# Per-tile segment sums for the last two edge groups: one-hot windows, weighted rows, PE accumulation and the kernel tail

A Trainium2 kernel in raw Bass, reviewed for correctness before it was run.

## The reference

~~~python
import numpy as np
import jax
import jax.numpy as jnp
def _softmax(x, axis=-1):
    return jax.nn.softmax(x, axis=axis)
def _gelu(x):
    return jax.nn.gelu(x, approximate=True)
def _silu(x):
    return jax.nn.silu(x)
def _sigmoid(x):
    return jax.nn.sigmoid(x)
def _layernorm(x, axis=-1, eps=1e-05):
    m = jnp.mean(x, axis=axis, keepdims=True)
    v = jnp.var(x, axis=axis, keepdims=True)
    return (x - m) / jnp.sqrt(v + eps)
def _scatter_add(tgt, idx, src, axis=0):
    return tgt.at[idx].add(src)
def _segment_sum(src, seg, n):
    return jax.ops.segment_sum(src, seg, n)
kernel_name = 'mk_gnn_preln_d1_gnn_r8_afa90a'
def setup_inputs(seed: int=0):
    np.random.seed(seed)
    _w = jnp.asarray
    def _rec_inputs():
        import jax
        import jax.numpy as jnp
        _gk = jax.random.key(seed)
        x = -0.0005121 + 1.001 * jax.random.normal(jax.random.fold_in(_gk, 1), (6250, 64), jnp.float32)
        _s = jax.random.randint(jax.random.fold_in(_gk, 2), (100000,), 0, 6250, jnp.int32)
        _d = jax.random.randint(jax.random.fold_in(_gk, 3), (100000,), 0, 6250, jnp.int32)
        _loop = jnp.arange(6250, dtype=jnp.int32)
        src = jnp.concatenate([_s, _d, _loop])
        dst = jnp.concatenate([_d, _s, _loop])
        _o = jnp.argsort(dst, stable=True)
        src = src[_o]
        dst = dst[_o]
        edge_attr_32 = -9.77346e-05 + 0.999888 * jax.random.normal(jax.random.fold_in(_gk, 12), (206250, 32), jnp.float32)
        return (x, src, dst, edge_attr_32)
    x, src, dst, edge_attr_32 = _rec_inputs()
    def _L0_gnn_setup():
        import jax, jax.numpy as jnp
        import numpy as np
        N_NODES = 6250
        N_EDGES = 200000
        NODE_DIM = 64
        EDGE_DIM = 32
        UNITS = 64
        def _glorot(key, shape):
            fan_in, fan_out = (shape[0], shape[1])
            lim = jnp.sqrt(6.0 / (fan_in + fan_out))
            return jax.random.uniform(key, shape, jnp.float32, -lim, lim)
        key = jax.random.key(seed)
        ks = jax.random.split(key, 16)
        msg_in = 2 * NODE_DIM + EDGE_DIM
        upd_in = NODE_DIM + UNITS
        return {'node_features': jax.random.normal(ks[0], (N_NODES, NODE_DIM), jnp.float32), 'edge_features': jax.random.normal(ks[1], (N_EDGES, EDGE_DIM), jnp.float32), 'senders': jax.random.randint(ks[2], (N_EDGES,), 0, N_NODES, jnp.int32), 'receivers': jnp.sort(jax.random.randint(ks[3], (N_EDGES,), 0, N_NODES, jnp.int32)), 'W1': _glorot(ks[4], (msg_in, UNITS)), 'b1': jnp.zeros((UNITS,), jnp.float32), 'W2': _glorot(ks[5], (UNITS, UNITS)), 'b2': jnp.zeros((UNITS,), jnp.float32), 'Wa1': _glorot(ks[6], (msg_in, UNITS)), 'ba1': jnp.zeros((UNITS,), jnp.float32), 'Wa2': _glorot(ks[7], (UNITS, 1)), 'ba2': jnp.zeros((1,), jnp.float32), 'Wu1': _glorot(ks[8], (upd_in, UNITS)), 'bu1': jnp.zeros((UNITS,), jnp.float32), 'Wu2': _glorot(ks[9], (UNITS, UNITS)), 'bu2': jnp.zeros((UNITS,), jnp.float32)}
    _L0_gnn_all = _L0_gnn_setup()
    _L0_gnn_in = {k: v for k, v in _L0_gnn_all.items() if k in ('W1', 'b1', 'W2', 'b2', 'Wa1', 'ba1', 'Wa2', 'ba2', 'Wu1', 'bu1', 'Wu2', 'bu2')}
    del _L0_gnn_all
    return {'x': x, 'src': src, 'dst': dst, 'edge_attr_32': edge_attr_32, 'L0_gnn_W1': _L0_gnn_in['W1'], 'L0_gnn_b1': _L0_gnn_in['b1'], 'L0_gnn_W2': _L0_gnn_in['W2'], 'L0_gnn_b2': _L0_gnn_in['b2'], 'L0_gnn_Wa1': _L0_gnn_in['Wa1'], 'L0_gnn_ba1': _L0_gnn_in['ba1'], 'L0_gnn_Wa2': _L0_gnn_in['Wa2'], 'L0_gnn_ba2': _L0_gnn_in['ba2'], 'L0_gnn_Wu1': _L0_gnn_in['Wu1'], 'L0_gnn_bu1': _L0_gnn_in['bu1'], 'L0_gnn_Wu2': _L0_gnn_in['Wu2'], 'L0_gnn_bu2': _L0_gnn_in['bu2']}
def reference(x, src, dst, edge_attr_32, L0_gnn_W1, L0_gnn_b1, L0_gnn_W2, L0_gnn_b2, L0_gnn_Wa1, L0_gnn_ba1, L0_gnn_Wa2, L0_gnn_ba2, L0_gnn_Wu1, L0_gnn_bu1, L0_gnn_Wu2, L0_gnn_bu2):
    import jax
    import jax.numpy as jnp
    def _L0_gnn_ref(node_features, edge_features, senders, receivers, W1, b1, W2, b2, Wa1, ba1, Wa2, ba2, Wu1, bu1, Wu2, bu2):
        import jax, jax.numpy as jnp
        import numpy as np
        N_NODES = 6250
        N_EDGES = 200000
        NODE_DIM = 64
        EDGE_DIM = 32
        UNITS = 64
        def _glorot(key, shape):
            fan_in, fan_out = (shape[0], shape[1])
            lim = jnp.sqrt(6.0 / (fan_in + fan_out))
            return jax.random.uniform(key, shape, jnp.float32, -lim, lim)
        act = jax.nn.swish
        msg_in = jnp.concatenate([node_features[senders], node_features[receivers], edge_features], axis=-1)
        messages = act(msg_in @ W1 + b1) @ W2 + b2
        att_logits = act(msg_in @ Wa1 + ba1) @ Wa2 + ba2
        att = jax.nn.softmax(att_logits, axis=0)
        messages = messages * att
        aggregated = jax.ops.segment_sum(messages, receivers, num_segments=node_features.shape[0])
        upd_in = jnp.concatenate([node_features, aggregated], axis=-1)
        return act(upd_in @ Wu1 + bu1) @ Wu2 + bu2
    h = jnp.maximum(_layernorm(x, axis=-1), 0.0)
    x = x + _L0_gnn_ref(h, edge_attr_32, src, dst, L0_gnn_W1, L0_gnn_b1, L0_gnn_W2, L0_gnn_b2, L0_gnn_Wa1, L0_gnn_ba1, L0_gnn_Wa2, L0_gnn_ba2, L0_gnn_Wu1, L0_gnn_bu1, L0_gnn_Wu2, L0_gnn_bu2)
    return x
_drawn_inputs = setup_inputs
def setup_inputs(seed=0):
    import zlib
    import numpy as np
    out = dict(_drawn_inputs(seed))
    spreads = {'L0_gnn_b1': (0.0, 2.0),
     'L0_gnn_b2': (0.0, 2.0),
     'L0_gnn_ba1': (0.0, 0.8),
     'L0_gnn_bu1': (0.0, 0.1),
     'L0_gnn_bu2': (0.0, 0.1)}
    factors = {'edge_attr_32': 8.0,
     'L0_gnn_W1': 8.0,
     'L0_gnn_W2': 8.0,
     'L0_gnn_Wa1': 8.0,
     'L0_gnn_Wa2': 8.0}
    for name, (base, spread) in spreads.items():
        noise = np.random.default_rng([zlib.crc32(name.encode()), seed]).standard_normal(out[name].shape)
        drawn = base * np.exp(spread * noise) if base else spread * noise
        out[name] = jnp.asarray(drawn.astype(out[name].dtype))
    for name, factor in factors.items():
        out[name] = (out[name] * factor).astype(out[name].dtype)
    return out
~~~

## The kernel before

This version passed the check below.

Parts that the change does not touch are left out, as marked.

~~~python
import concourse.bass as bass
from concourse import mybir
from contextlib import ExitStack
N_EDGES = 206250
EDGE_TILES = 20
F32 = mybir.dt.float32
I32 = mybir.dt.int32
ALU = mybir.AluOpType
ACT = mybir.ActivationFunctionType
AX = mybir.AxisListType
def build(nc, x, src, dst, dst_row, efT, W1, b1, W2, b2, Wa1, ba1, Wa2, ba2, Wu1, bu1, Wu2, bu2, out):
    N, D = x.shape
    DE, C = efT.shape
    U = W2.shape[0]
    E = N_EDGES
    P = 128
    H2 = 2 * U
    U1 = U + 1
    TG = EDGE_TILES
    GE = TG * P
    NG = -(-C // GE)
    LAST = NG - 1
    TQ = 4
    NQ = TG // TQ
    TL = (C - LAST * GE) // P
    DUP = C - E
    WIN = P - DE
    NT = -(-N // P)
    NP = NT * P
    LT = N - (NT - 1) * P
    NBT = 4
    NB = NT // NBT
    NPAIR = (NT + 1) // 2
    UT = 8
    UB = NT // UT
    RING = 6
    RUNS = 2
    SEGS = 2 * RUNS
    ACT_ODD = 6
# ... lines 40 to 42 left out
    PIECES = [(0, 4 * NBT), (4 * NBT, 8 * NBT), (8 * NBT, NT)]
    EPS = 1e-5
    LOW = -3.0e38
    p_tab = nc.dram_tensor("p_tab", (N, H2), F32).ap()
    q_tab = nc.dram_tensor("q_tab", (N, H2), F32).ap()
    ctx = ExitStack()
    with ctx:
        def sb(name, shape, dt=F32):
            return ctx.enter_context(nc.sbuf_tensor(name, shape, dt))
        def sem(name):
            return ctx.enter_context(nc.semaphore(name))
# ... lines 54 to 85 left out
        zp = sb("zp", [P, 1])
        w2T = sb("w2T", [U, U1])
        ww = sb("ww", [U1, U])
        wws = sb("wws", [U1, U])
        bad1 = sb("bad1", [1, 4])
        flag = sb("flag", [1, 1], I32)
        src_all = sb("src_all", [P, C // P], I32)
        src_i = sb("src_i", [P, TG], I32)
        dst_g = sb("dst_g", [P, TG], I32)
        dst_b = sb("dst_b", [WIN, TG * P], I32)
        rel = sb("rel", [P, C // P])
        rel_g = sb("rel_g", [P, 2, TG])
        q_win = sb("q_win", [P, 2, H2])
        p_rows = sb("p_rows", [P, 2, TG * H2])
        first_run = sb("first_run", [P, C // P])
        hot = sb("hot", [P, SEGS * WIN])
        run_sum = sb("run_sum", [P, SEGS, U1])
        comb = sb("comb", [P, 2, TG * P])
        s2 = sb("s2", [P, 2, TG, 2 * U1])
        prod = sb("prod", [P, 3 * TQ, U])
        lg = sb("lg", [P, TG])
        lgb = sb("lgb", [P, 4 * TG])
        qmax = sb("qmax", [32, 1])
        qmaxB = sb("qmaxB", [32, 32])
        top = sb("top", [32, 1])
        pmax = sb("pmax", [P, 1])
        gmax = sb("gmax", [1, 1])
        neg_max = sb("neg_max", [P, NG])
        fade = sb("fade", [P, 2])
        vs = sb("vs", [P, 2, TG * U1])
        acc = sb("acc", [U1, NP])
# ... lines 117 to 129 left out
        bank = [ctx.enter_context(nc.psum_tensor(f"bank{i}", [P, 512], F32)) for i in range(8)]
# ... lines 131 to 189 left out
        def by_act(b):
            return 2 * max(0, min(b + 1, ACT_ODD)) + max(0, b + 1 - ACT_ODD)
        def by_dve(b):
            return max(0, min(b + 1, NB) - ACT_ODD)
        def written_before(i):
            return 16 * (i // RING)
        def rows_stored(eng, fills):
            for k in range(RING):
                eng.wait_ge(row_st[k], 16 * len(range(k, fills, RING)))
        def is_last(g):
            return isinstance(g, int) and g == LAST
        def following(g):
            return tuple(g + k if not isinstance(g, int) or g + k <= LAST else None for k in (1, 2))
        def tiles(g):
            return TL if is_last(g) else TG
        def runs(t, g):
            return t[:, g * TG:g * TG + tiles(g)].rearrange("p (r t) -> p r t", r=RUNS)
        def per(a, g, n):
            return (g - a) * (n // 2) + n
        def halves(t):
            return t.rearrange("p (t h u) -> p t h u", t=TQ, h=2)
        def silu_rows(a, q):
            return s2[:, a, q * TQ:(q + 1) * TQ, :].rearrange("p t (h u) -> p t h u", h=2)[:, :, :, 0:U]
        def load_window(eng, g, a):
            node = eng.value_load(base_i[0:1, bass.ds(g, 1)], min_val=0, max_val=N - WIN)
            eng.dma_start(q_win[0:WIN, a, :], q_tab[bass.ds(node, WIN), :]).then_inc(win_ld[a], 16)
        def load_ef(eng, g, a, s):
            T = tiles(g)
            eng.dma_start(comb[WIN:P, a, 0:T * P], efT[:, bass.ds(g * GE, T * P)]).then_inc(s, 16)
        def load_dst_b(eng, g):
            T = tiles(g)
            eng.dma_start(dst_b[:, 0:T * P], dst_row[:, bass.ds(g * GE, T * P)].broadcast_to([WIN, T * P])).then_inc(dst_b_ld, 16)
        x_t = x[0:(NT - 1) * P, :].rearrange("(t p) d -> p t d", p=P)
        p_t = p_tab[0:(NT - 1) * P, :].rearrange("(t p) d -> p t d", p=P)
        q_t = q_tab[0:(NT - 1) * P, :].rearrange("(t p) d -> p t d", p=P)
        out_t = out[0:(NT - 1) * P, :].rearrange("(t p) d -> p t d", p=P)
        WS = 16 * (2 * 2 + 4 + 2 + 3 + 1 + 4)
        block = ctx.enter_context(nc.Block())
        @block.sync
        def _(sp):
            for h in (0, 2):
                t0, t1 = PIECES[h][0], min(PIECES[h][1], NT - 1)
                sp.dma_start(x_sb[:, t0:t1, :], x_t[:, t0:t1, :]).then_inc(x_ld[h], 16)
            sp.wait_ge(zeroed, 1)
            sp.dma_start(x_sb[0:LT, NT - 1, :], x[(NT - 1) * P:N, :]).then_inc(x_ld[2], 16)
# ... lines 235 to 241 left out
            for a in range(2):
                sp.dma_start(q_win[WIN:P, a, 0:U], W1[2 * D:2 * D + DE, :]).then_inc(w_ld2, 16)
                sp.dma_start(q_win[WIN:P, a, U:H2], Wa1[2 * D:2 * D + DE, :]).then_inc(w_ld2, 16)
            sp.dma_start(wa2[:], Wa2.rearrange("a b -> b a").broadcast_to([P, U])).then_inc(w_ld2, 16)
            sp.dma_start(ba2c[:], ba2[None, :].broadcast_to([P, 1])).then_inc(w_ld2, 16)
            sp.dma_start(w2e[0:U, :], W2).then_inc(w_ld2, 16)
            sp.dma_start(w2e[U:U1, :], b2[None, :]).then_inc(w_ld2, 16)
            for j in range(2):
                half = slice(j * D, (j + 1) * D)
                sp.dma_start(bu1c[half, :], bu1[:, None]).then_inc(w_ld2, 16)
            sp.dma_start(b_q[:, 0:U], b1[None, :].broadcast_to([P, U])).then_inc(w_ld2, 16)
            sp.dma_start(b_q[:, U:H2], ba1[None, :].broadcast_to([P, U])).then_inc(w_ld2, 16)
            sp.dma_start(bu2b[:], bu2[None, :].broadcast_to([P, D])).then_inc(w_ld2, 16)
            sp.dma_start(wu1a[:], Wu1[D:D + U, :]).then_inc(w_ld2, 16)
            sp.wait_ge(blank, 3)
# ... lines 257 to 353 left out
        def _(act):
# ... lines 355 to 394 left out
            HALF = [(0, 2 * TQ * P), (2 * TQ * P, TG * P)]
# ... lines 396 to 447 left out
            with act.If(misfit == 1):
                def group_any(g):
# ... lines 450 to 452 left out
                    act.wait_ge(g_negm, g + 1)
                    nc.scalar.activation(ps_w[:, 0:tiles(g)], lgb[:, 0:tiles(g)], ACT.Exp, bias=neg_max[:, 1:2]).then_inc(g_w, 1)
                    nc.scalar.activation(fade[:, 0:1], neg_max[:, 0:1], ACT.Exp, scale=-1.0, bias=neg_max[:, 1:2]).then_inc(g_w, 1)
                group_any(0)
# ... lines 457 to 465 left out
        def _(pe):
            pe.wait_ge(ident_ok, 1)
            pe.wait_ge(w_ld, 128)
            def transpose_rows(b):
                pe.wait_ge(hn_ok, min(b // NBT, 2) + 1)
                wait(pe, h_ok, b - 1)
                for k in range((tiles_of(b) + 1) // 2):
                    pair = xc[:, 4 * b + 2 * k:4 * b + 2 * k + 2, :].rearrange("p t d -> p (t d)")
                    last = nc.tensor.transpose(ps_hT[b % 2][:, k * P:(k + 1) * P], pair, ident[:])
                last.then_inc(hT_done, 1)
            def table_rows(b, w, done):
                for t in range(tiles_of(b)):
                    k, half = t // 2, slice(t % 2 * D, (t % 2 + 1) * D)
                    last = nc.tensor.matmul(ps_p[b % 2][t % 2][:, k * H2:(k + 1) * H2], hP[half, (2 * b + k) * P:(2 * b + k + 1) * P], w[half, :],
                                            start=True, stop=True)
                last.then_inc(done, 1)
            transpose_rows(0)
            for b in range(NB + 1):
# ... lines 484 to 489 left out
                if b == 9:
                    pe.wait_ge(base_ok, 1)
                    nc.tensor.matmul(ps_small[:, 0:NG], ones[0:1, :], base_f[:], start=True, stop=True).then_inc(baseB_done, 1)
            for b in range(NB + 1):
                if b == 0:
# ... lines 495 to 499 left out
            pe.wait_ge(baseB_ok, 1)
            nc.tensor.transpose(ps_ww[0:U, 0:U1], w2e[:], ident[0:U1, 0:U1]).then_inc(ww_done, 1)
            pe.wait_ge(ww_ok, 1)
            nc.tensor.matmul(ps_ww[0:U1, 0:U], w2T[:], wu1a[:], start=True, stop=True).then_inc(ww_done, 1)
            pe.wait_ge(ww_ok, 2)
            pe.wait_ge(q_ok, NB + 1)
            def zmm(g, a, q):
                if q == 0:
                    pe.wait_ge(ef_ld[a], per(a, g, 16))
                    pe.wait_ge(win_ld[a], per(a, g, 16))
                wait(pe, silu_ok, (g - 1) * NQ + q + 1)
                if q in (0, 2):
                    pe.wait_ge(comb_ok, 2 * g + 1 + q // 2)
                for t in range(q * TQ, (q + 1) * TQ):
                    last = nc.tensor.matmul(ps_z[q][:, (t % TQ) * H2:(t % TQ + 1) * H2], comb[:, a, t * P:(t + 1) * P], q_win[:, a, :],
                                            start=True, stop=True)
                last.then_inc(z_done, 1)
            def sums(g):
                pe.wait_ge(hot_ok, g + 1)
                wait(pe, acc_ok, g)
                pe.wait_ge(run_ok, 2 * g + 2)
                if g == 1:
                    pe.wait_ge(bad_ok, 1)
                    nc.tensor.transpose(ps_part[0:1, P:2 * P], bad[:, 2:3], ident[:])
                run_sums()
            def run_sums():
                for i in range(SEGS):
                    last = nc.tensor.matmul(ps_part[0:U1, 0:WIN], run_sum[:, i, :], hot[:, i * WIN:(i + 1) * WIN], start=(i == 0), stop=(i == SEGS - 1))
                last.then_inc(part_done, 1)
            def group(g, a):
                nxt = following(g)[0]
                late = not (isinstance(g, int) and g == 0)
                quarters = range(tiles(nxt) // TQ) if nxt is not None else []
                for q in [q for q in (0,) if q in quarters]:
                    zmm(nxt, 1 - a, q)
                for q in [q for q in (1, 2) if q in quarters]:
                    zmm(nxt, 1 - a, q)
                if late:
                    sums(g - 1)
                for q in [q for q in (3, 4) if q in quarters]:
                    zmm(nxt, 1 - a, q)
            def own_part(b):
                n = (units(b) + 1) // 2 * P
                wait(pe, su_ok, b - 5)
                nc.tensor.matmul(ps_u[b][0:rows_of(b), 0:n], wu1d[:, 0:rows_of(b)], hP[:, b * UT // 2 * P:b * UT // 2 * P + n], start=True, stop=False)
            for q in range(NQ):
                zmm(0, 0, q)
            groups(pe, group)
            pe.wait_ge(silu_ok, (LAST - 1) * NQ + 5)
            own_part(0)
            own_part(1)
            pe.wait_ge(silu_ok, LAST * NQ + TL // TQ)
            for b in range(2, 5):
                own_part(b)
            pe.wait_ge(zp_ok, 1)
            nc.tensor.matmul(ps_zall, ones[:], zp[:], start=True, stop=True).then_inc(zall_done, 1)
            sums(LAST)
            pe.wait_ge(flag_ok, 1)
            misfit = pe.value_load(flag[0:1, 0:1], min_val=0, max_val=1)
            with pe.If(misfit == 1):
                def group_any(g):
                    pe.wait_ge(g_ld, (g + 1) * 48)
                    T = tiles(g)
                    for q in range(T // TQ):
                        wait(pe, g_th, g * NQ + q - 1)
                        pe.sem_inc(turn, 1)
                        for t in range(q * TQ, (q + 1) * TQ):
                            last = nc.tensor.matmul(ps_z[q % 2][:, (t % TQ) * H2:(t % TQ + 1) * H2], comb[WIN:P, 0, t * P:(t + 1) * P], q_win[WIN:P, 0, :],
                                                    start=True, stop=True)
                        last.then_inc(g_z, 1)
                    pe.wait_ge(g_pmax, g + 1)
                    nc.tensor.transpose(ps_small[0:1, 0:P], pmax[:], ident[:]).then_inc(g_maxT, 1)
                    pe.wait_ge(g_gmax, g + 1)
                    nc.tensor.matmul(ps_small[:, 0:1], ones[0:1, :], gmax[:], start=True, stop=True).then_inc(g_maxB, 1)
                    pe.wait_ge(g_v, g + 1)
                    def tile_sums(i):
                        pe.wait_ge(g_hot, i + 1)
                        for t in range(T):
                            last = nc.tensor.matmul(ps_part[0:U1, 0:P], v[:, t, :], hot_g[:, t, :], start=(t == 0), stop=(t == T - 1))
                        last.then_inc(g_part, 1)
                    pe.sem_inc(turn, 1)
                    with pe.Fori(0, NT) as i:
# ... lines 582 to 586 left out
                pe.wait_ge(g_zp, 1)
                nc.tensor.matmul(ps_zall, ones[:], zp[:], start=True, stop=True).then_inc(g_zall, 1)
                own_part(2)
                own_part(3)
                pe.wait_ge(g_scale, 1)
            pe.wait_ge(scale_ok, 1)
            def aggregate(b):
                n = (units(b) + 1) // 2
                pe.wait_ge(scaled_ok, b + 1)
                for j in range(min(2, units(b))):
                    cols = acc[:, b * UT * P:(b * UT + units(b)) * P].rearrange("p (t n) -> p t n", n=P)[:, j::2, :]
                    last = nc.tensor.matmul(ps_u[b][j * U:(j + 1) * U, 0:n * P].rearrange("p (t n) -> p t n", n=P), wws[:], cols,
                                            start=False, stop=True)
                last.then_inc(u_done, 1)
            def new_rows(b):
                pe.wait_ge(su_ok, b + 1)
                wait(pe, y_ok, b - 1)
                for k in range((units(b) + 1) // 2):
                    n = D * min(2, units(b) - 2 * k)
                    last = nc.tensor.matmul(ps_y[b % 2][:, k * P:k * P + n], su[0:n, b % 2, k * P:(k + 1) * P], wu2d[0:n, 0:n], start=True, stop=True)
                last.then_inc(y_done, 1)
            own_part(5)
            for b in range(UB + 1):
# ... lines 610 to 616 left out
        def _(dve):
# ... lines 618 to 623 left out
            def centre(h):
                ts, big = slice(*PIECES[h]), [P, PIECES[h][1] - PIECES[h][0], D]
                dve.wait_ge(x_ld[h], 32 if h == 2 else 16)
                chain(nc.vector.tensor_reduce(stat[:, 0, ts], x_sb[:, ts, :], AX.X, ALU.add))
                chain(nc.vector.tensor_scalar(stat[:, 1, ts], stat[:, 0, ts], 1.0 / D, None, ALU.mult))
                nc.vector.tensor_tensor(xc[:, ts, :], x_sb[:, ts, :], stat[:, 1, ts].unsqueeze(2).broadcast_to(big), ALU.subtract).then_inc(xc_ok, 1)
            def variance(h):
                ts = slice(*PIECES[h])
                dve.wait_ge(sq_ok, h + 1)
                chain(nc.vector.tensor_reduce(stat[:, 2, ts], sq[:, ts, :], AX.X, ALU.add))
                nc.vector.tensor_scalar(var[:, ts], stat[:, 2, ts], 1.0 / D, EPS, ALU.mult, ALU.add).then_inc(var_ok, 1)
            def inverse_root(count, a, b):
                ts = slice(a, b)
# ... lines 637 to 642 left out
            def normalise(h):
                ts, big = slice(*PIECES[h]), [P, PIECES[h][1] - PIECES[h][0], D]
                nc.vector.tensor_tensor(xc[:, ts, :], xc[:, ts, :], scale[:, ts].unsqueeze(2).broadcast_to(big), ALU.mult).then_inc(hn_ok, 1)
            def take_p(b):
                dve.wait_ge(p_done, b + 1)
                wait(dve, row_st[b % RING], written_before(b))
                nc.vector.tensor_copy(rows[:, b % RING, 1::2, :], ps_p[b % 2][1][:, 0:2 * H2].rearrange("p (k u) -> p k u", u=H2)).then_inc(p_dve, 1)
            def take_q(b):
# ... lines 651 to 653 left out
                for j in range(min(2, tiles_of(b))):
                    n = (tiles_of(b) + 1) // 2
                    last = nc.vector.tensor_tensor(rows[:, i % RING, j:tiles_of(b):2, :], ps_p[b % 2][j][:, 0:n * H2].rearrange("p (k u) -> p k u", u=H2),
                                                   b_q[:].unsqueeze(1).broadcast_to([P, n, H2]), ALU.add)
                last.then_inc(q_ok, 1)
            centre(0)
            centre(1)
# ... lines 661 to 676 left out
            dve.wait_ge(const_ok, 4)
            nc.vector.tensor_scalar(row_of[:], ps_small[:, 0:NG], -1.0, row_no[:], ALU.mult, ALU.add).then_inc(row_ok, 1)
            nc.vector.tensor_copy(base[:], ps_small[:, 0:NG]).then_inc(baseB_ok, 1)
            dve.wait_ge(w_ld2, WS)
# ... lines 681 to 684 left out
            CG = LAST * TG
            nc.vector.tensor_tensor(rel[:, 0:CG].rearrange("p (g t) -> p g t", t=TG), dst_i[:, 0:CG].rearrange("p (g t) -> p g t", t=TG),
                                    base[:, 0:LAST].unsqueeze(2).broadcast_to([P, LAST, TG]), ALU.subtract).then_inc(rel_ok, 1)
            nc.vector.tensor_scalar(rel[:, CG:CG + TL], dst_i[:, CG:CG + TL], base[:, LAST:NG], None, ALU.subtract).then_inc(rel_ok, 1)
            dve.wait_ge(ww_done, 1)
            nc.vector.tensor_copy(w2T[:], ps_ww[0:U, 0:U1]).then_inc(ww_ok, 1)
# ... lines 691 to 698 left out
            def worst_fit():
# ... lines 700 to 705 left out
                chain(nc.vector.scalar_tensor_tensor(bad[:, 2:3], bad[:, 1:2], -1.0, bad[:, 0:1], ALU.mult, ALU.max))
                for lo, hi, n in ((0, LAST * TG, TG // RUNS), (LAST * TG, C // P, TL // RUNS)):
                    of_run = rel[:, lo:hi].rearrange("p (r t) -> p r t", t=n)
                    for keep, end in ((first_run, 0), (fits, n - 1)):
                        nc.vector.tensor_tensor(keep[:, lo:hi].rearrange("p (r t) -> p r t", t=n), of_run,
                                                of_run[:, :, end:end + 1].broadcast_to([P, (hi - lo) // n, n]), ALU.is_equal).then_inc(run_fit, 1)
                dve.wait_ge(run_fit, 4)
                chain(nc.vector.tensor_tensor(fits[:], fits[:], first_run[:], ALU.max))
                chain(nc.vector.tensor_reduce(bad[:, 0:1], fits[:], AX.X, ALU.min))
                chain(nc.vector.tensor_scalar(bad[:, 0:1], bad[:, 0:1], -1.0, 1.0, ALU.mult, ALU.add))
                nc.vector.tensor_tensor(bad[:, 2:3], bad[:, 2:3], bad[:, 0:1], ALU.max).then_inc(bad_ok, 1)
            def set_flag():
                dve.wait_ge(misfit_ok, 1)
                chain(nc.vector.tensor_tensor(bad1[:, 2:3], bad1[:, 1:2], bad1[:, 0:1], ALU.max))
                nc.vector.tensor_scalar(flag[:], bad1[:, 2:3], 0.0, None, ALU.is_gt).then_inc(flag_ok, 1)
            def one_hots(g):
                n = tiles(g) // RUNS
                nc.vector.tensor_tensor(hot[:].rearrange("p (r k n) -> p r k n", r=RUNS, k=2),
                                        iota_c[:, 0:WIN].unsqueeze(1).unsqueeze(1).broadcast_to([P, RUNS, 2, WIN]),
                                        runs(rel, g)[:, :, 0::n - 1].unsqueeze(3).broadcast_to([P, RUNS, 2, WIN]), ALU.is_equal).then_inc(hot_ok, 1)
            def set_ref(g, node):
                nc.vector.tensor_scalar(ref[:, bass.ds(node, WIN)], ones[0:U1, 0:WIN], neg_max[0:U1, bass.ds(g, 1)], -1.0, ALU.mult, ALU.mult).then_inc(ref_ok, 1)
            def base_node(g):
                return dve.value_load(base_i[0:1, bass.ds(g, 1)], min_val=0, max_val=N - WIN)
            def add_part(g, a, node=None):
                node = base_node(g) if node is None else node
                dve.wait_ge(part_done, g + 1)
                if g == 1:
                    nc.vector.tensor_reduce(bad1[:, 1:2], ps_part[0:1, P:2 * P], AX.X, ALU.max).then_inc(misfit_ok, 1)
                    set_flag()
                win = acc[:, bass.ds(node, WIN)]
                nc.vector.scalar_tensor_tensor(win, win, fade[0:U1, a:a + 1], ps_part[0:U1, 0:WIN], ALU.mult, ALU.add).then_inc(acc_ok, 1)
                set_ref(g, node)
                nc.vector.scalar_tensor_tensor(zp[:], zp[:], fade[:, a:a + 1], wsum[:, a:a + 1], ALU.mult, ALU.add).then_inc(ref_ok, 1)
            def logits(a, q0, q1, silu_sem, silu_count, s_sem, base_count):
                t0, t1 = q0 * TQ, q1 * TQ
                att = s2[:, a, t0:t1, U1:U1 + U]
                dve.wait_ge(silu_sem, silu_count)
                wait(dve, s_sem, base_count)
                nc.vector.tensor_tensor(prod[:, 0:t1 - t0], att, wa2c.unsqueeze(1).broadcast_to([P, t1 - t0, U]), ALU.mult).then_inc(s_sem, 1)
                dve.wait_ge(s_sem, base_count + 1)
                nc.vector.tensor_reduce(lg[:, t0:t1], prod[:, 0:t1 - t0], AX.X, ALU.add).then_inc(s_sem, 1)
            def weigh(T, a, ab):
                nc.vector.tensor_reduce(wsum[:, a:a + 1], ps_w[:, 0:T], AX.X, ALU.add)
                return nc.vector.tensor_tensor(v[:, 0:T, :], s2[:, ab, 0:T, 0:U1], ps_w[:, 0:T].unsqueeze(2).broadcast_to([P, T, U1]), ALU.mult)
            def segment_sums(g, a):
                T = tiles(g)
                n = T // RUNS
                here = slice(g * TG, g * TG + T)
                weighed = [vs[:, k, 0:T * U1].rearrange("p (r u t) -> p r u t", r=RUNS, u=U1) for k in range(2)]
                nc.vector.tensor_tensor(w_run[:, 0, 0:T], ps_w[:, 0:T], first_run[:, here], ALU.mult).then_inc(w_run_ok, 1)
                nc.vector.scalar_tensor_tensor(w_run[:, 1, 0:T], first_run[:, here], 0.5, ps_w[:, 0:T], ALU.is_lt, ALU.mult).then_inc(w_run_ok, 1)
                for k in range(2):
                    dve.wait_ge(w_run_ok, 2 * g + 1 + k)
                    nc.vector.tensor_tensor(weighed[k].rearrange("p r u t -> p r t u"), s2[:, a, 0:T, 0:U1].rearrange("p (r t) u -> p r t u", r=RUNS),
                                            w_run[:, k, 0:T].rearrange("p (r t) -> p r t", r=RUNS).unsqueeze(3).broadcast_to([P, RUNS, n, U1]), ALU.mult).then_inc(v_ok, 1)
                for k in range(2):
                    dve.wait_ge(v_ok, 2 * g + 1 + k)
                    nc.vector.tensor_reduce(run_sum[:, k::2, :], weighed[k], AX.X, ALU.add).then_inc(run_ok, 1)
            def add_rows(g, a, q):
                dve.wait_ge(z_done, g * NQ + q + 1)
                dve.wait_ge(gath[a][q], per(a, g, 16 * TQ))
                n = 0
                if q == 3:
                    n = H2
                    nc.vector.tensor_tensor(ps_z[q][:, 0:n], ps_z[q][:, 0:n], p_rows[:, a, q * 512:q * 512 + n], ALU.add).then_inc(tile_ok, 1)
                nc.vector.tensor_tensor(ps_z[q][:, n:], ps_z[q][:, n:], p_rows[:, a, q * 512 + n:(q + 1) * 512], ALU.add).then_inc(z_ok, 1)
            def biased(g):
                T = tiles(g)
                dve.wait_ge(s_ok, (g + 1) * 4)
                nc.vector.tensor_scalar(lgb[:, 0:T], lg[:, 0:T], ba2c[:], None, ALU.add).then_inc(lg_ok, 1)
                for k in range(1, 4):
                    lanes = slice(32 * k, 32 * (k + 1))
                    nc.vector.tensor_scalar(lgb[0:32, k * T:(k + 1) * T], lg[lanes, 0:T], ba2c[lanes, :], None, ALU.add).then_inc(lg_ok, 1)
            def lane_max(g):
                T = tiles(g)
                dve.wait_ge(lg_ok, 4 * (g + 1))
                nc.vector.tensor_reduce(qmax[:], lgb[0:32, 0:4 * T], AX.X, ALU.max).then_inc(qmax_ok, 1)
            def spread_max(g):
                dve.wait_ge(qmax_ok, g + 1)
                nc.vector.transpose(qmaxB[:], qmax[:].broadcast_to([32, 32])).then_inc(qmaxB_ok, 1)
                dve.wait_ge(qmaxB_ok, g + 1)
                nc.vector.tensor_reduce(top[:], qmaxB[:], AX.X, ALU.max).then_inc(top_ok, 1)
            def running_max(g):
                dve.wait_ge(top_ok, g + 1)
                wait(dve, negm_ok, 4 * g)
                for k in range(4):
                    nm = neg_max[32 * k:32 * (k + 1), bass.ds(g, 1)]
                    if g == 0:
                        nc.vector.tensor_scalar(nm, top[:], -1.0, None, ALU.mult).then_inc(negm_ok, 1)
                    else:
                        nc.vector.scalar_tensor_tensor(nm, top[:], -1.0, neg_max[0:32, bass.ds(g - 1, 1)], ALU.mult, ALU.min).then_inc(negm_ok, 1)
            def weighted(g, a):
                T = tiles(g)
                dve.wait_ge(w_ok, 2 * g + 2)
                nc.vector.tensor_reduce(wsum[:, a:a + 1], ps_w[:, 0:T], AX.X, ALU.add)
                segment_sums(g, a)
            def group(g, a):
                late = g > 0
                add_rows(g, a, 0)
                if late:
                    logits(1 - a, 2, NQ, silu_ok, g * NQ, s_ok, g * 4 - 2)
                add_rows(g, a, 1)
                if late:
                    biased(g - 1)
                add_rows(g, a, 2)
                if late:
                    lane_max(g - 1)
                    spread_max(g - 1)
                    running_max(g - 1)
                logits(a, 0, 2, silu_ok, g * NQ + 2, s_ok, g * 4)
                if g < LAST - 1:
                    add_rows(g, a, 3)
                    add_rows(g, a, 4)
                if g > 1:
                    add_part(g - 2, a)
                if late:
                    one_hots(g - 1)
                    weighted(g - 1, 1 - a)
                if g == LAST - 1:
                    add_rows(g, a, 3)
                    add_rows(g, a, 4)
            def last_group(g, a):
                Q = TL // TQ
                nodes = base_node(LAST - 1), base_node(LAST)
                add_rows(g, a, 0)
                logits(1 - a, 2, NQ, silu_ok, g * NQ, s_ok, g * 4 - 2)
                biased(g - 1)
                lane_max(g - 1)
                spread_max(g - 1)
                running_max(g - 1)
                add_part(g - 2, a)
                one_hots(g - 1)
                weighted(g - 1, 1 - a)
                add_rows(g, a, 1)
                logits(a, 0, 2, silu_ok, g * NQ + 2, s_ok, g * 4)
                add_rows(g, a, 2)
                logits(a, 2, Q, silu_ok, g * NQ + Q, s_ok, g * 4 + 2)
                biased(g)
                lane_max(g)
                return nodes
            def total_weight(zall_done, zall_ok, rz_ok, scale_ok):
                dve.wait_ge(zall_done, 1)
                nc.vector.tensor_copy(zall[:], ps_zall).then_inc(zall_ok, 1)
                dve.wait_ge(zall_ok, 1)
                nc.vector.reciprocal(rz[:], zall[:]).then_inc(rz_ok, 1)
                dve.wait_ge(rz_ok, 1)
                nc.vector.tensor_scalar(wws[:], ww[:], rz[0:U1, :], None, ALU.mult).then_inc(scale_ok, 1)
            for g in range(LAST):
                group(g, g % 2)
                if g == 0:
                    worst_fit()
                if g == 2:
                    nc.vector.tensor_tensor(x_sb[:], x_sb[:], bu2c.unsqueeze(1).broadcast_to([P, NT, D]), ALU.add).then_inc(x_ok, 1)
            node_before, node = last_group(LAST, 0)
            spread_max(LAST)
            running_max(LAST)
            dve.wait_ge(negm_ok, 4 * NG)
            nc.vector.tensor_copy(last_neg[:], neg_max[:, LAST:NG]).then_inc(low_ok, 1)
            add_part(LAST - 1, 1, node_before)
            one_hots(LAST)
            dve.wait_ge(ref_ok, 2 * LAST)
            set_ref(LAST, node)
            dve.wait_ge(w_ok, 2 * NG)
            nc.vector.tensor_tensor(ps_w[:, 0:TL], ps_w[:, 0:TL], mask[:], ALU.mult).then_inc(wm_ok, 1)
            dve.wait_ge(wm_ok, 1)
            nc.vector.tensor_reduce(wsum[:, 0:1], ps_w[:, 0:TL], AX.X, ALU.add).then_inc(ws_ok, 1)
            dve.wait_ge(ws_ok, 1)
            nc.vector.scalar_tensor_tensor(zp[:], zp[:], fade[:, 0:1], wsum[:, 0:1], ALU.mult, ALU.add).then_inc(zp_ok, 1)
            segment_sums(LAST, 0)
            total_weight(zall_done, zall_ok, rz_ok, scale_ok)
            misfit = dve.value_load(flag[0:1, 0:1], min_val=0, max_val=1)
            with dve.If(misfit == 1):
                nc.vector.memset(acc[:], 0.0).then_inc(g_acc0, 1)
                nc.vector.memset(neg_max[:, 0:1], -LOW).then_inc(g_acc0, 1)
                nc.vector.memset(zp[:], 0.0).then_inc(g_acc0, 1)
                dve.wait_ge(g_acc0, 3)
                dve.wait_ge(g_step, 1)
                def group_any(g):
                    nc.vector.memset(bad[:, 0:1], 0.0).then_inc(g_start, 1)
                    k = [0]
                    per_group = NQ + 6
                    T = tiles(g)
                    def link(ins):
                        k[0] += 1
# ... lines 891 to 893 left out
                    for q in range(T // TQ):
                        dve.wait_ge(g_z, g * NQ + q + 1)
                        link(nc.vector.tensor_tensor(ps_z[q % 2][:], ps_z[q % 2][:], p_rows[:, 0, q * 512:(q + 1) * 512], ALU.add))
                        nc.vector.tensor_tensor(ps_z[q % 2][:], ps_z[q % 2][:], p_rows[:, 1, q * 512:(q + 1) * 512], ALU.add).then_inc(g_zok, 1)
                        logits(0, q, q + 1, g_th, g * NQ + q + 1, g_silu, (g * NQ + q) * 2)
                    dve.wait_ge(g_silu, (g * NQ + T // TQ) * 2)
                    link(nc.vector.tensor_scalar(lgb[:, 0:T], lg[:, 0:T], ba2c[:], None, ALU.add))
                    nc.vector.tensor_reduce(pmax[:], lgb[:, 0:T], AX.X, ALU.max).then_inc(g_pmax, 1)
                    dve.wait_ge(g_maxT, g + 1)
                    nc.vector.tensor_reduce(gmax[:], ps_small[0:1, 0:P], AX.X, ALU.max).then_inc(g_gmax, 1)
                    dve.wait_ge(g_maxB, g + 1)
                    nc.vector.scalar_tensor_tensor(neg_max[:, 1:2], ps_small[:, 0:1], -1.0, neg_max[:, 0:1], ALU.mult, ALU.min).then_inc(g_negm, 1)
                    dve.wait_ge(g_w, 2 * g + 2)
                    link(nc.vector.tensor_copy(neg_max[:, 0:1], neg_max[:, 1:2]))
                    if is_last(g):
                        link(nc.vector.tensor_tensor(ps_w[:, 0:T], ps_w[:, 0:T], mask[:], ALU.mult))
                    weigh(T, 0, 0).then_inc(g_v, 1)
                    dve.wait_ge(g_v, g + 1)
                    link(nc.vector.scalar_tensor_tensor(zp[:], zp[:], fade[:, 0:1], wsum[:, 0:1], ALU.mult, ALU.add))
# ... lines 913 to 917 left out
                    def tile_sums(i, count):
                        nc.vector.tensor_scalar(rel_g[:, 1, 0:T], rel_g[:, 0, 0:T], tile0[:, bass.ds(i, 1)], None, ALU.subtract).then_inc(g_rel, 1)
                        dve.wait_ge(g_rel, count + 1)
                        nc.vector.tensor_tensor(hot_g[:, 0:T, :], iota_c.unsqueeze(1).broadcast_to([P, T, P]),
                                                rel_g[:, 1, 0:T].unsqueeze(2).broadcast_to([P, T, P]), ALU.is_equal).then_inc(g_hot, 1)
                        dve.wait_ge(g_part, count + 1)
                        cols = acc[:, bass.ds(i * P, P)]
                        nc.vector.tensor_tensor(cols, cols, ps_part[0:U1, 0:P], ALU.add).then_inc(g_acc, 1)
                        dve.wait_ge(g_acc, count + 1)
                    dve.sem_inc(turn, 1)
# ... lines 928 to 937 left out
                nc.vector.memset(fade[:, 0:1], 1.0).then_inc(g_acc0, 1)
                nc.vector.memset(ps_part[0:U1, 0:WIN], 0.0).then_inc(g_acc0, 1)
                dve.wait_ge(g_acc0, 6)
            dve.wait_ge(part_done, NG)
            win = acc[:, bass.ds(node, WIN)]
            nc.vector.scalar_tensor_tensor(win, win, fade[0:U1, 0:1], ps_part[0:U1, 0:WIN], ALU.mult, ALU.add).then_inc(acc_ok, 1)
            dve.wait_ge(acc_ok, NG)
            def rescale(b):
                c = slice(b * UT * P, (b * UT + units(b)) * P)
                dve.wait_ge(refx_ok, b + 1)
                nc.vector.tensor_tensor(acc[:, c], acc[:, c], ref[:, c], ALU.mult).then_inc(scaled_ok, 1)
            def whole_y(b):
                n = units(b)
                dve.wait_ge(y_done, b + 1)
                wait(dve, out_st[b % 2], 8 * (b - b % 2))
                nc.vector.tensor_tensor(y[:, b % 2, 0:n, :], ps_y[b % 2][:, 0:n * D].rearrange("p (t d) -> p t d", t=n),
                                        x_sb[:, b * UT:b * UT + n, :], ALU.add).then_inc(y_ok, 1)
            dve.wait_ge(x_ok, 1)
            rescale(0)
# ... lines 957 to 961 left out
_INS = ["x"] + ["L0_gnn_" + n for n in ("W1", "b1", "W2", "b2", "Wa1", "ba1", "Wa2", "ba2", "Wu1", "bu1", "Wu2", "bu2")]
def kernel(**inputs):
# ... lines 964 to 966 left out
    P = 128
    GE = EDGE_TILES * P
# ... lines 969 to 983 left out
    for name in ["x", "src", "dst", "dst_row", "efT"] + _INS[1:]:
        a = np.ascontiguousarray(laid[name])
        arrays[name] = a
        args.append(nc.dram_tensor(name, a.shape, mybir.dt.from_np(a.dtype), kind="ExternalInput").ap())
    args.append(nc.dram_tensor("out", inputs["x"].shape, F32, kind="ExternalOutput").ap())
# ... lines 989 to 992 left out
~~~

## The change

For the last two edge groups the kernel drops the two-run split, with its weight masks, weighted copies and run reductions, and sums each tile on the tensor engine instead. DVE builds one one-hot window per tile into an enlarged `hot` and writes the weighted rows once into `v`. PE then accumulates one product per tile into `ps_part`. For the final group the one-hots are built in halves, and the total-weight product sits between the tile products, to shorten the tail on DVE.

~~~diff
--- before.py
+++ after.py
@@ -97,9 +97,9 @@
         rel_g = sb("rel_g", [P, 2, TG])
         q_win = sb("q_win", [P, 2, H2])
         p_rows = sb("p_rows", [P, 2, TG * H2])
         first_run = sb("first_run", [P, C // P])
-        hot = sb("hot", [P, SEGS * WIN])
+        hot = sb("hot", [P, TG * WIN])
         run_sum = sb("run_sum", [P, SEGS, U1])
         comb = sb("comb", [P, 2, TG * P])
         s2 = sb("s2", [P, 2, TG, 2 * U1])
         prod = sb("prod", [P, 3 * TQ, U])
@@ -201,8 +201,14 @@
         def following(g):
             return tuple(g + k if not isinstance(g, int) or g + k <= LAST else None for k in (1, 2))
         def tiles(g):
             return TL if is_last(g) else TG
+        def by_tile(g):
+            return g >= LAST - 1
+        def products(g):
+            return tiles(g) if by_tile(g) else SEGS
+        def hots_ready(g):
+            return g + 1 + max(0, g + 2 - LAST)
         def runs(t, g):
             return t[:, g * TG:g * TG + tiles(g)].rearrange("p (r t) -> p r t", r=RUNS)
         def per(a, g, n):
             return (g - a) * (n // 2) + n
@@ -514,18 +520,21 @@
                     last = nc.tensor.matmul(ps_z[q][:, (t % TQ) * H2:(t % TQ + 1) * H2], comb[:, a, t * P:(t + 1) * P], q_win[:, a, :],
                                             start=True, stop=True)
                 last.then_inc(z_done, 1)
             def sums(g):
-                pe.wait_ge(hot_ok, g + 1)
+                pe.wait_ge(hot_ok, hots_ready(g))
                 wait(pe, acc_ok, g)
-                pe.wait_ge(run_ok, 2 * g + 2)
+                if by_tile(g):
+                    pe.wait_ge(v_ok, LAST - 1 + g)
+                else:
+                    pe.wait_ge(run_ok, 2 * g + 2)
                 if g == 1:
                     pe.wait_ge(bad_ok, 1)
                     nc.tensor.transpose(ps_part[0:1, P:2 * P], bad[:, 2:3], ident[:])
-                run_sums()
-            def run_sums():
-                for i in range(SEGS):
-                    last = nc.tensor.matmul(ps_part[0:U1, 0:WIN], run_sum[:, i, :], hot[:, i * WIN:(i + 1) * WIN], start=(i == 0), stop=(i == SEGS - 1))
+                n = products(g)
+                for i in range(n):
+                    what = v[:, i, :] if by_tile(g) else run_sum[:, i, :]
+                    last = nc.tensor.matmul(ps_part[0:U1, 0:WIN], what, hot[:, i * WIN:(i + 1) * WIN], start=(i == 0), stop=(i == n - 1))
                 last.then_inc(part_done, 1)
             def group(g, a):
                 nxt = following(g)[0]
                 late = not (isinstance(g, int) and g == 0)
@@ -550,11 +559,18 @@
             own_part(1)
             pe.wait_ge(silu_ok, LAST * NQ + TL // TQ)
             for b in range(2, 5):
                 own_part(b)
-            pe.wait_ge(zp_ok, 1)
-            nc.tensor.matmul(ps_zall, ones[:], zp[:], start=True, stop=True).then_inc(zall_done, 1)
-            sums(LAST)
+            pe.wait_ge(acc_ok, LAST)
+            pe.wait_ge(v_ok, 2 * LAST - 1)
+            for t in range(TL):
+                if t in (0, TL // 2):
+                    pe.wait_ge(hot_ok, hots_ready(LAST) - 1 + 2 * t // TL)
+                if t == TL // 2 + 2:
+                    pe.wait_ge(zp_ok, 1)
+                    nc.tensor.matmul(ps_zall, ones[:], zp[:], start=True, stop=True).then_inc(zall_done, 1)
+                last = nc.tensor.matmul(ps_part[0:U1, 0:WIN], v[:, t, :], hot[:, t * WIN:(t + 1) * WIN], start=(t == 0), stop=(t == TL - 1))
+            last.then_inc(part_done, 1)
             pe.wait_ge(flag_ok, 1)
             misfit = pe.value_load(flag[0:1, 0:1], min_val=0, max_val=1)
             with pe.If(misfit == 1):
                 def group_any(g):
@@ -717,11 +733,17 @@
             def set_flag():
                 dve.wait_ge(misfit_ok, 1)
                 chain(nc.vector.tensor_tensor(bad1[:, 2:3], bad1[:, 1:2], bad1[:, 0:1], ALU.max))
                 nc.vector.tensor_scalar(flag[:], bad1[:, 2:3], 0.0, None, ALU.is_gt).then_inc(flag_ok, 1)
-            def one_hots(g):
+            def tile_hots(g, k):
+                T = tiles(g)
+                t0, n = k * (T // 2), T // 2
+                nc.vector.tensor_tensor(hot[:, t0 * WIN:(t0 + n) * WIN].rearrange("p (t n) -> p t n", t=n),
+                                        iota_c[:, 0:WIN].unsqueeze(1).broadcast_to([P, n, WIN]),
+                                        rel[:, g * TG + t0:g * TG + t0 + n].unsqueeze(2).broadcast_to([P, n, WIN]), ALU.is_equal).then_inc(hot_ok, 1)
+            def run_hots(g):
                 n = tiles(g) // RUNS
-                nc.vector.tensor_tensor(hot[:].rearrange("p (r k n) -> p r k n", r=RUNS, k=2),
+                nc.vector.tensor_tensor(hot[:, 0:SEGS * WIN].rearrange("p (r k n) -> p r k n", r=RUNS, k=2),
                                         iota_c[:, 0:WIN].unsqueeze(1).unsqueeze(1).broadcast_to([P, RUNS, 2, WIN]),
                                         runs(rel, g)[:, :, 0::n - 1].unsqueeze(3).broadcast_to([P, RUNS, 2, WIN]), ALU.is_equal).then_inc(hot_ok, 1)
             def set_ref(g, node):
                 nc.vector.tensor_scalar(ref[:, bass.ds(node, WIN)], ones[0:U1, 0:WIN], neg_max[0:U1, bass.ds(g, 1)], -1.0, ALU.mult, ALU.mult).then_inc(ref_ok, 1)
@@ -797,10 +819,13 @@
                         nc.vector.scalar_tensor_tensor(nm, top[:], -1.0, neg_max[0:32, bass.ds(g - 1, 1)], ALU.mult, ALU.min).then_inc(negm_ok, 1)
             def weighted(g, a):
                 T = tiles(g)
                 dve.wait_ge(w_ok, 2 * g + 2)
-                nc.vector.tensor_reduce(wsum[:, a:a + 1], ps_w[:, 0:T], AX.X, ALU.add)
-                segment_sums(g, a)
+                if by_tile(g):
+                    weigh(T, a, a).then_inc(v_ok, 1)
+                else:
+                    nc.vector.tensor_reduce(wsum[:, a:a + 1], ps_w[:, 0:T], AX.X, ALU.add)
+                    segment_sums(g, a)
             def group(g, a):
                 late = g > 0
                 add_rows(g, a, 0)
                 if late:
@@ -819,9 +844,9 @@
                     add_rows(g, a, 4)
                 if g > 1:
                     add_part(g - 2, a)
                 if late:
-                    one_hots(g - 1)
+                    run_hots(g - 1)
                     weighted(g - 1, 1 - a)
                 if g == LAST - 1:
                     add_rows(g, a, 3)
                     add_rows(g, a, 4)
@@ -834,9 +859,10 @@
                 lane_max(g - 1)
                 spread_max(g - 1)
                 running_max(g - 1)
                 add_part(g - 2, a)
-                one_hots(g - 1)
+                tile_hots(g - 1, 0)
+                tile_hots(g - 1, 1)
                 weighted(g - 1, 1 - a)
                 add_rows(g, a, 1)
                 logits(a, 0, 2, silu_ok, g * NQ + 2, s_ok, g * 4)
                 add_rows(g, a, 2)
@@ -862,18 +888,19 @@
             running_max(LAST)
             dve.wait_ge(negm_ok, 4 * NG)
             nc.vector.tensor_copy(last_neg[:], neg_max[:, LAST:NG]).then_inc(low_ok, 1)
             add_part(LAST - 1, 1, node_before)
-            one_hots(LAST)
+            tile_hots(LAST, 0)
             dve.wait_ge(ref_ok, 2 * LAST)
             set_ref(LAST, node)
             dve.wait_ge(w_ok, 2 * NG)
             nc.vector.tensor_tensor(ps_w[:, 0:TL], ps_w[:, 0:TL], mask[:], ALU.mult).then_inc(wm_ok, 1)
             dve.wait_ge(wm_ok, 1)
+            nc.vector.tensor_tensor(v[:, 0:TL, :], s2[:, 0, 0:TL, 0:U1], ps_w[:, 0:TL].unsqueeze(2).broadcast_to([P, TL, U1]), ALU.mult).then_inc(v_ok, 1)
+            tile_hots(LAST, 1)
             nc.vector.tensor_reduce(wsum[:, 0:1], ps_w[:, 0:TL], AX.X, ALU.add).then_inc(ws_ok, 1)
             dve.wait_ge(ws_ok, 1)
             nc.vector.scalar_tensor_tensor(zp[:], zp[:], fade[:, 0:1], wsum[:, 0:1], ALU.mult, ALU.add).then_inc(zp_ok, 1)
-            segment_sums(LAST, 0)
             total_weight(zall_done, zall_ok, rz_ok, scale_ok)
             misfit = dve.value_load(flag[0:1, 0:1], min_val=0, max_val=1)
             with dve.If(misfit == 1):
                 nc.vector.memset(acc[:], 0.0).then_inc(g_acc0, 1)
~~~

## The check

The check is the build for the chip, then a run in the instruction-level simulator with its race detector on. The run must end, and the outputs must be finite and agree with the reference within bounds. The ways it can end:

A. it passes
B. a data race: two accesses to the same memory (SBUF, PSUM or DRAM) that nothing orders, a PSUM bank conflict among them
C. a semaphore race: a wait that different increments can meet, or an increment or clear that is not ordered with a wait and can change what the wait sees
D. deadlock or hang: instructions wait on each other for ever, whether the build finds the cycle, the simulator stops, or the run times out
E. NaN or inf turns up in an output or on the way
F. wrong values: finite, but they differ from the reference by more than the check allows
G. a read of memory that was never written or still holds another tile's data, or an access out of bounds
H. the build refuses the kernel: no space, an operand or instruction that the hardware rules do not allow, or a check of the builder such as low-precision accumulation
I. the chip stops the program with an error

## The review, before the run

Constants: E = 206250 and groups of 20 tiles give NG = 81, LAST = 80, TL = 12 and WIN = 96. `by_tile` holds for groups 79 and 80.

**`v`, written by DVE and read by PE (highest risk).** Before the change PE read `run_sum` behind `run_ok`. Now it reads `v` behind `v_ok`, so the count has to be exact.
- `segment_sums` increments `v_ok` twice per group. Its own wait, `dve.wait_ge(v_ok, 2 * g + 1 + k)`, confirms this.
- It still runs for groups 0 to 78, which is 79 groups, so `v_ok` is 158 before group 79 is weighed.
- `weigh(T, a, a).then_inc(v_ok, 1)` for group 79 makes it 159. The write of `v` for group 80 makes it 160.
- `sums(79)` waits with `pe.wait_ge(v_ok, LAST - 1 + g)`, that is 80 - 1 + 79 = 158. Group 78 already met that value.
- The tail waits with `pe.wait_ge(v_ok, 2 * LAST - 1)`, that is 159. Group 79 already met that value.

Both waits are one short; the right values are `LAST + g` and `2 * LAST`.

Nothing else in `sums(79)` covers the gap. `hot_ok >= 81` comes from `tile_hots(79, 1)` and `acc_ok >= 79` from `add_part(78)`. In `last_group` both precede `weighted(g - 1, 1 - a)`. DVE then still waits for `w_ok`, reduces `wsum` and only then writes `v`. PE is free to start its 20 products on the old contents while DVE overwrites them.

In the tail, `acc_ok >= 80` and `hot_ok >= 82` both come before the write of `v` for group 80. Tiles 0 to 5 are therefore unordered with it. Tiles 6 to 11 are covered indirectly, because `tile_hots(LAST, 1)` follows the write in DVE order.

The old bytes are finite weighted rows from an earlier group, so NaN is unlikely. Without a race detector the result would be wrong sums.

**`hot_ok`.** There are 79 from `run_hots`, then 81, 82 and 83. `hots_ready` gives 79, 81 and 83 for groups 78, 79 and 80. The tail waits 82 at t = 0 and 83 at t = 6. These are right.

**Reuse of `hot` and `v`.** `add_part(78)` waits `part_done >= 79` before the one-hots of group 79. `add_part(79)` waits 80 before those of group 80 and before its `v`. Safe.

**`part_done`.** The tail loop adds one, giving 81 for `dve.wait_ge(part_done, NG)`. Safe.

**Tail cycle.** PE waits `zp_ok` at t = 8. DVE reaches `zp_ok` without needing a later PE product, then waits `zall_done`. No deadlock.

**`ps_zall` inside the open `ps_part` group.** A `start=True` product in the same bank and quadrants would clear the written-bits, as the Trainium skill's PSUM page states. The bank assignment is not shown. Before the change, DVE could copy `ps_zall` while PE wrote `ps_part` for the last group. A version that passed therefore points to separate banks.

**`ps_w`, `s2`, `wsum`.** ACT's next write of `ps_w` follows `running_max`, which follows the previous weighing in DVE order. The `mask` product is waited on with `wm_ok` before `v` is written. Hidden ACT waits on `w_run_ok` or `run_ok` would hang, but the shown orderings make them unnecessary.

**Shapes.** `rel` columns reach 1600 + 12 = 1612 = C // P. `hot` reaches 20 * 96. Both fit.

**Build.** `hot` grows by 6144 bytes per partition, and SBUF is already well filled. `g >= LAST - 1` needs an integer `g` on PE. `sums` already tested `if g == 1`, which suggests integers reach it, but `groups` is not shown.

Least trust: the two `v_ok` waits on PE.

Chances: A 3%, B 82%, C 2%, D 2%, E 1%, F 4%, G 1%, H 5%, I 0%.

Forecast: B.

## The result

The version failed with a data race.

~~~text
RaceCondition: Single-core race (core 0)
READ(vs) without proper synchronization with prior op WRITE(vs) which is DVE instruction #2645, but this READ is only synchronized with DVE instructions through #2643.
Prior Instruction I-18884 : DVE TensorTensor out=[dt.float32@vs_set:[[2600, 128], [1, 1300]]] in=[dt.float32@s2_set+2600:[[5200, 128], [130, 20], [1, 65]], dt.float32@bank5_set+256:[[512, 128], [1, 20], [0, 65]]] op=AluOpType.mult  update:S[v_ok]++1
Current Instruction I-12373 :  PE Matmult wait:S[v_ok]>=158 out=[dt.float32@bank6_set:[[512, 65], [1, 96]]] in=[dt.float32@hot_set:[[1920, 128], [1, 96]], dt.float32@vs_set:[[2600, 128], [1, 65]]] start_tensor_calc=True stop_tensor_calc=False tile_size=(128, 128) tile_position=(0, 0) 
~~~

## The repair

A later version passed the same check. Against the failing version:

~~~diff
--- before.py
+++ after.py
@@ -518,19 +518,19 @@
                     pe.wait_ge(comb_ok, 2 * g + 1 + q // 2)
                 for t in range(q * TQ, (q + 1) * TQ):
                     last = nc.tensor.matmul(ps_z[q][:, (t % TQ) * H2:(t % TQ + 1) * H2], comb[:, a, t * P:(t + 1) * P], q_win[:, a, :],
                                             start=True, stop=True)
                 last.then_inc(z_done, 1)
             def sums(g):
                 pe.wait_ge(hot_ok, hots_ready(g))
                 wait(pe, acc_ok, g)
                 if by_tile(g):
-                    pe.wait_ge(v_ok, LAST - 1 + g)
+                    pe.wait_ge(v_ok, LAST + g)
                 else:
                     pe.wait_ge(run_ok, 2 * g + 2)
                 if g == 1:
                     pe.wait_ge(bad_ok, 1)
                     nc.tensor.transpose(ps_part[0:1, P:2 * P], bad[:, 2:3], ident[:])
                 n = products(g)
                 for i in range(n):
                     what = v[:, i, :] if by_tile(g) else run_sum[:, i, :]
                     last = nc.tensor.matmul(ps_part[0:U1, 0:WIN], what, hot[:, i * WIN:(i + 1) * WIN], start=(i == 0), stop=(i == n - 1))
@@ -555,19 +555,19 @@
                 zmm(0, 0, q)
             groups(pe, group)
             pe.wait_ge(silu_ok, (LAST - 1) * NQ + 5)
             own_part(0)
             own_part(1)
             pe.wait_ge(silu_ok, LAST * NQ + TL // TQ)
             for b in range(2, 5):
                 own_part(b)
             pe.wait_ge(acc_ok, LAST)
-            pe.wait_ge(v_ok, 2 * LAST - 1)
+            pe.wait_ge(v_ok, 2 * LAST)
             for t in range(TL):
                 if t in (0, TL // 2):
                     pe.wait_ge(hot_ok, hots_ready(LAST) - 1 + 2 * t // TL)
                 if t == TL // 2 + 2:
                     pe.wait_ge(zp_ok, 1)
                     nc.tensor.matmul(ps_zall, ones[:], zp[:], start=True, stop=True).then_inc(zall_done, 1)
                 last = nc.tensor.matmul(ps_part[0:U1, 0:WIN], v[:, t, :], hot[:, t * WIN:(t + 1) * WIN], start=(t == 0), stop=(t == TL - 1))
             last.then_inc(part_done, 1)
             pe.wait_ge(flag_ok, 1)
~~~

## Which parts matter

Each of these was run through the same check:

- only the part of the repair at lines 527 to 527 (from `pe.wait_ge(v_ok, LAST - 1 + g)`) of the failing version: failed with a data race ("RaceCondition: Single-core race (core 0) / WRITE(vs) without proper synchronization with prior op READ(vs) which is PE instruction #2081, but this WRITE is only synchronized with PE instructions through #2075. / Prior Instruction I-12403 :  PE Matmult wait:S[hot_ok]>=82 out=[dt.float32@bank6_set:[[512, 65], [1, 96]]] in=[dt.float32@hot_set:[[1920, 128], [1, 96]], dt.float32@vs_set:[[2600, 128], [1, 65]]] start_tensor_calc=True stop_tensor_calc=False tile_size=(128, 128) tile_position=(0, 0) ")
- only the part of the repair at lines 564 to 564 (from `pe.wait_ge(v_ok, 2 * LAST - 1)`) of the failing version: failed with a data race, as before

## Why

The fault is in two waits on the tensor engine: `pe.wait_ge(v_ok, LAST - 1 + g)` in `sums`, and `pe.wait_ge(v_ok, 2 * LAST - 1)` in the tail. Each is one short of the write of `v` that it should wait for.

The arithmetic, with LAST = 80:
- `segment_sums` raises `v_ok` twice per group. Its own wait, `dve.wait_ge(v_ok, 2 * g + 1 + k)`, has the same base.
- It runs for groups 0 to 78, so `v_ok` stands at 158 before group 79 is weighed.
- `weigh(T, a, a).then_inc(v_ok, 1)` for group 79 brings 159. The write of `v` for group 80 brings 160.
- `sums(79)` waits for 80 - 1 + 79 = 158. The tail waits for 159. In both places the group before had already met the count.

The first message is `sums(79)`. The DVE write covers 1300 elements (20 tiles of 65) and reads `s2_set+2600`, the second half of `s2`. That is `weighted(79, 1)`. The reader waits on `S[v_ok]>=158` and is the first product of its chain, with `start_tensor_calc=True`.

The best cover the reader has is `hot_ok >= 81`, raised by `tile_hots(g - 1, 1)`. Between that and the write, DVE issues the `wsum` reduction. Three consecutive instructions, with the reader covered only to the first, match "through #2643" against #2645, if waits are not numbered.

The run with only line 527 repaired shows the second wait. The reader there waits on `S[hot_ok]>=82`, which is `hots_ready(LAST) - 1` = 82, so it is t = 0 of the tail loop. This time the tool lists the read as the prior access, so in that run PE probably read `vs` before the unordered DVE write.

The DVE write that collides is the one for group 80. DVE's latest knowledge of PE is `part_done` from `sums(79)`, through `add_part(LAST - 1, 1, node_before)`. After that chain PE issues `own_part(0)` to `own_part(4)`, five products, and then t = 0. That is six steps, which matches #2075 to #2081.

In the tail only tiles 0 to 5 are exposed. Tiles 6 to 11 wait for `hot_ok` = 83, which comes from `tile_hots(LAST, 1)`, and DVE issues that after the write of `v`.

Both changed lines of the repair are needed. `LAST + g` gives 159 at g = 79, and `2 * LAST` gives 160. Each can be met only once the write of that very group has finished, so the order is real and the checker is not merely silenced.

The runs of parts decide this. Line 527 alone moves the failure to the tail, and line 564 alone fails as before. The repaired version passes with nothing else altered. So the `hot_ok` counts, the larger `hot`, the split one-hots and the `ps_zall` product inside the tail loop are not causes.

Not settled: how far the values would have been wrong. All three failing runs ended at a race.

## On a chip

The fault could do harm on a chip: the engines run independently, and the Trainium skill's page "Trainium Architecture — The Big Picture" calls unsynchronised access to the same memory a real hazard. PE could multiply the one-hots of group 79 or 80 with bytes of `vs` left by the group before, giving finite but wrong sums with no error. This rests on that page and on the code; no chip run is shown.

## The review in hindsight

The forecast was right, in letter and in place. The deciding step was to count increments over the trips, "79 groups, so `v_ok` is 158 before group 79 is weighed", and set that against the waits' 158 and 159.

The second step mattered as much: asking whether another semaphore covered the gap. It found that `hot_ok` 81 and `acc_ok` 79 come before the write in DVE order, and that in the tail only tiles 0 to 5 are open. The run of line 527 alone confirmed that for t = 0.

One sentence is too firm: "Without a race detector the result would be wrong sums." In the first failure the tool lists the write as the prior access, so that product may have read the new rows in that run. The code supports "could be wrong", depending on timing.

The open points on the bank of `ps_zall`, on SBUF space and on an integer `g` were left as inferences. The repaired version passed with all three unchanged, which closes them for this check.

## What to carry to other kernels

When a change makes some loop trips raise a semaphore a different number of times, recount its value at the first trip of the new kind. Unless another wait before the read covers the write, the wait must reach the raise made by the very write that the reader needs, or by a later compute instruction of the same engine, which lies beyond what the earlier trips alone reach. If it is one short, look at every other wait before the read and see whether its increment falls before or after the write in the producer's order. Search for the same count in a hand-written tail: here the second wait had the same error, and repairing the first alone exposed it.
